# First version of a hand-synchronised embedding gather, two-layer pairwise-interaction network and MLP tower over eight batch tiles

A Trainium2 kernel in raw Bass, reviewed for correctness before it was run.

## The reference

~~~python
import numpy as np
import jax
import jax.numpy as jnp
def _softmax(x, axis=-1):
    return jax.nn.softmax(x, axis=axis)
def _gelu(x):
    return jax.nn.gelu(x, approximate=True)
def _silu(x):
    return jax.nn.silu(x)
def _sigmoid(x):
    return jax.nn.sigmoid(x)
def _layernorm(x, axis=-1, eps=1e-05):
    m = jnp.mean(x, axis=axis, keepdims=True)
    v = jnp.var(x, axis=axis, keepdims=True)
    return (x - m) / jnp.sqrt(v + eps)
def _scatter_add(tgt, idx, src, axis=0):
    return tgt.at[idx].add(src)
def _segment_sum(src, seg, n):
    return jax.ops.segment_sum(src, seg, n)
kernel_name = 'mk_dlrm_tower_d1_rec_r8_6d6032'
def setup_inputs(seed: int=0):
    np.random.seed(seed)
    _w = jnp.asarray
    def _rec_inputs():
        import jax
        import jax.numpy as jnp
        _tk = jax.random.key(seed)
        dense_ctx = jax.random.normal(jax.random.fold_in(_tk, 190), (1024, 16), jnp.float32)
        ids = jnp.stack([jax.random.randint(jax.random.fold_in(_tk, 200 + f), (1024,), 0, v, jnp.int32) for f, v in enumerate([12500, 12500, 125000, 125000, 12500, 1000, 12500, 1000, 125000, 1000, 125000, 12500, 12500, 12500, 125000, 1250, 125000, 1000, 1250, 12500, 125000, 1250, 1250, 125000, 125000, 125000, 1250, 125000, 1000, 1250, 1250, 12500, 125000, 1250, 1250, 12500, 1250, 125000, 1000])], axis=1)
        tbl_0 = 0.05 * jax.random.normal(jax.random.fold_in(_tk, 500 + 0), (12500, 16), jnp.float32)
        tbl_1 = 0.05 * jax.random.normal(jax.random.fold_in(_tk, 500 + 1), (12500, 16), jnp.float32)
        tbl_2 = 0.05 * jax.random.normal(jax.random.fold_in(_tk, 500 + 2), (125000, 16), jnp.float32)
        tbl_3 = 0.05 * jax.random.normal(jax.random.fold_in(_tk, 500 + 3), (125000, 16), jnp.float32)
        tbl_4 = 0.05 * jax.random.normal(jax.random.fold_in(_tk, 500 + 4), (12500, 16), jnp.float32)
        tbl_5 = 0.05 * jax.random.normal(jax.random.fold_in(_tk, 500 + 5), (1000, 16), jnp.float32)
        tbl_6 = 0.05 * jax.random.normal(jax.random.fold_in(_tk, 500 + 6), (12500, 16), jnp.float32)
        tbl_7 = 0.05 * jax.random.normal(jax.random.fold_in(_tk, 500 + 7), (1000, 16), jnp.float32)
        tbl_8 = 0.05 * jax.random.normal(jax.random.fold_in(_tk, 500 + 8), (125000, 16), jnp.float32)
        tbl_9 = 0.05 * jax.random.normal(jax.random.fold_in(_tk, 500 + 9), (1000, 16), jnp.float32)
        tbl_10 = 0.05 * jax.random.normal(jax.random.fold_in(_tk, 500 + 10), (125000, 16), jnp.float32)
        tbl_11 = 0.05 * jax.random.normal(jax.random.fold_in(_tk, 500 + 11), (12500, 16), jnp.float32)
        tbl_12 = 0.05 * jax.random.normal(jax.random.fold_in(_tk, 500 + 12), (12500, 16), jnp.float32)
        tbl_13 = 0.05 * jax.random.normal(jax.random.fold_in(_tk, 500 + 13), (12500, 16), jnp.float32)
        tbl_14 = 0.05 * jax.random.normal(jax.random.fold_in(_tk, 500 + 14), (125000, 16), jnp.float32)
        tbl_15 = 0.05 * jax.random.normal(jax.random.fold_in(_tk, 500 + 15), (1250, 16), jnp.float32)
        tbl_16 = 0.05 * jax.random.normal(jax.random.fold_in(_tk, 500 + 16), (125000, 16), jnp.float32)
        tbl_17 = 0.05 * jax.random.normal(jax.random.fold_in(_tk, 500 + 17), (1000, 16), jnp.float32)
        tbl_18 = 0.05 * jax.random.normal(jax.random.fold_in(_tk, 500 + 18), (1250, 16), jnp.float32)
        tbl_19 = 0.05 * jax.random.normal(jax.random.fold_in(_tk, 500 + 19), (12500, 16), jnp.float32)
        tbl_20 = 0.05 * jax.random.normal(jax.random.fold_in(_tk, 500 + 20), (125000, 16), jnp.float32)
        tbl_21 = 0.05 * jax.random.normal(jax.random.fold_in(_tk, 500 + 21), (1250, 16), jnp.float32)
        tbl_22 = 0.05 * jax.random.normal(jax.random.fold_in(_tk, 500 + 22), (1250, 16), jnp.float32)
        tbl_23 = 0.05 * jax.random.normal(jax.random.fold_in(_tk, 500 + 23), (125000, 16), jnp.float32)
        tbl_24 = 0.05 * jax.random.normal(jax.random.fold_in(_tk, 500 + 24), (125000, 16), jnp.float32)
        tbl_25 = 0.05 * jax.random.normal(jax.random.fold_in(_tk, 500 + 25), (125000, 16), jnp.float32)
        tbl_26 = 0.05 * jax.random.normal(jax.random.fold_in(_tk, 500 + 26), (1250, 16), jnp.float32)
        tbl_27 = 0.05 * jax.random.normal(jax.random.fold_in(_tk, 500 + 27), (125000, 16), jnp.float32)
        tbl_28 = 0.05 * jax.random.normal(jax.random.fold_in(_tk, 500 + 28), (1000, 16), jnp.float32)
        tbl_29 = 0.05 * jax.random.normal(jax.random.fold_in(_tk, 500 + 29), (1250, 16), jnp.float32)
        tbl_30 = 0.05 * jax.random.normal(jax.random.fold_in(_tk, 500 + 30), (1250, 16), jnp.float32)
        tbl_31 = 0.05 * jax.random.normal(jax.random.fold_in(_tk, 500 + 31), (12500, 16), jnp.float32)
        tbl_32 = 0.05 * jax.random.normal(jax.random.fold_in(_tk, 500 + 32), (125000, 16), jnp.float32)
        tbl_33 = 0.05 * jax.random.normal(jax.random.fold_in(_tk, 500 + 33), (1250, 16), jnp.float32)
        tbl_34 = 0.05 * jax.random.normal(jax.random.fold_in(_tk, 500 + 34), (1250, 16), jnp.float32)
        tbl_35 = 0.05 * jax.random.normal(jax.random.fold_in(_tk, 500 + 35), (12500, 16), jnp.float32)
        tbl_36 = 0.05 * jax.random.normal(jax.random.fold_in(_tk, 500 + 36), (1250, 16), jnp.float32)
        tbl_37 = 0.05 * jax.random.normal(jax.random.fold_in(_tk, 500 + 37), (125000, 16), jnp.float32)
        tbl_38 = 0.05 * jax.random.normal(jax.random.fold_in(_tk, 500 + 38), (1000, 16), jnp.float32)
        _rk = jax.random.fold_in(_tk, 7)
        W_top1 = 0.0606339 * jax.random.normal(jax.random.fold_in(_tk, 801), (272, 512), jnp.float32)
        W_top2 = 0.0441942 * jax.random.normal(jax.random.fold_in(_tk, 802), (512, 256), jnp.float32)
        W_top3 = 0.0625 * jax.random.normal(jax.random.fold_in(_tk, 803), (256, 1), jnp.float32)
        b_top1 = jnp.zeros((512,), jnp.float32)
        b_top2 = jnp.zeros((256,), jnp.float32)
        return (dense_ctx, ids, tbl_0, tbl_1, tbl_2, tbl_3, tbl_4, tbl_5, tbl_6, tbl_7, tbl_8, tbl_9, tbl_10, tbl_11, tbl_12, tbl_13, tbl_14, tbl_15, tbl_16, tbl_17, tbl_18, tbl_19, tbl_20, tbl_21, tbl_22, tbl_23, tbl_24, tbl_25, tbl_26, tbl_27, tbl_28, tbl_29, tbl_30, tbl_31, tbl_32, tbl_33, tbl_34, tbl_35, tbl_36, tbl_37, tbl_38, W_top1, b_top1, W_top2, b_top2, W_top3)
    dense_ctx, ids, tbl_0, tbl_1, tbl_2, tbl_3, tbl_4, tbl_5, tbl_6, tbl_7, tbl_8, tbl_9, tbl_10, tbl_11, tbl_12, tbl_13, tbl_14, tbl_15, tbl_16, tbl_17, tbl_18, tbl_19, tbl_20, tbl_21, tbl_22, tbl_23, tbl_24, tbl_25, tbl_26, tbl_27, tbl_28, tbl_29, tbl_30, tbl_31, tbl_32, tbl_33, tbl_34, tbl_35, tbl_36, tbl_37, tbl_38, W_top1, b_top1, W_top2, b_top2, W_top3 = _rec_inputs()
    def _L0_rec_setup():
        import jax, jax.numpy as jnp
        import numpy as np
        B, F0, D = (256, 39, 16)
        H1, H2 = (128, 128)
        key = jax.random.key(seed)
        k1, k2, k3 = jax.random.split(key, 3)
        x = jax.random.normal(k1, (B, F0, D), dtype=jnp.float32)
        def xavier(k, out_c, in_c):
            bound = np.sqrt(6.0 / (in_c + out_c)).astype(np.float32)
            return jax.random.uniform(k, (out_c, in_c, 1), dtype=jnp.float32, minval=-bound, maxval=bound)
        W0 = xavier(k2, H1, F0 * F0)
        W1 = xavier(k3, H2, F0 * H1)
        return {'input': x, 'W0': W0, 'W1': W1}
    _L0_rec_all = _L0_rec_setup()
    _L0_rec_in = {k: v for k, v in _L0_rec_all.items() if k in ('W0', 'W1')}
    del _L0_rec_all
    return {'dense_ctx': dense_ctx, 'ids': ids, 'tbl_0': tbl_0, 'tbl_1': tbl_1, 'tbl_2': tbl_2, 'tbl_3': tbl_3, 'tbl_4': tbl_4, 'tbl_5': tbl_5, 'tbl_6': tbl_6, 'tbl_7': tbl_7, 'tbl_8': tbl_8, 'tbl_9': tbl_9, 'tbl_10': tbl_10, 'tbl_11': tbl_11, 'tbl_12': tbl_12, 'tbl_13': tbl_13, 'tbl_14': tbl_14, 'tbl_15': tbl_15, 'tbl_16': tbl_16, 'tbl_17': tbl_17, 'tbl_18': tbl_18, 'tbl_19': tbl_19, 'tbl_20': tbl_20, 'tbl_21': tbl_21, 'tbl_22': tbl_22, 'tbl_23': tbl_23, 'tbl_24': tbl_24, 'tbl_25': tbl_25, 'tbl_26': tbl_26, 'tbl_27': tbl_27, 'tbl_28': tbl_28, 'tbl_29': tbl_29, 'tbl_30': tbl_30, 'tbl_31': tbl_31, 'tbl_32': tbl_32, 'tbl_33': tbl_33, 'tbl_34': tbl_34, 'tbl_35': tbl_35, 'tbl_36': tbl_36, 'tbl_37': tbl_37, 'tbl_38': tbl_38, 'W_top1': W_top1, 'b_top1': b_top1, 'W_top2': W_top2, 'b_top2': b_top2, 'W_top3': W_top3, 'L0_rec_W0': _L0_rec_in['W0'], 'L0_rec_W1': _L0_rec_in['W1']}
def reference(dense_ctx, ids, tbl_0, tbl_1, tbl_2, tbl_3, tbl_4, tbl_5, tbl_6, tbl_7, tbl_8, tbl_9, tbl_10, tbl_11, tbl_12, tbl_13, tbl_14, tbl_15, tbl_16, tbl_17, tbl_18, tbl_19, tbl_20, tbl_21, tbl_22, tbl_23, tbl_24, tbl_25, tbl_26, tbl_27, tbl_28, tbl_29, tbl_30, tbl_31, tbl_32, tbl_33, tbl_34, tbl_35, tbl_36, tbl_37, tbl_38, W_top1, b_top1, W_top2, b_top2, W_top3, L0_rec_W0, L0_rec_W1):
    import jax
    import jax.numpy as jnp
    def _L0_rec_ref(input, W0, W1):
        import jax, jax.numpy as jnp
        import numpy as np
        B, F0, D = (256, 39, 16)
        H1, H2 = (128, 128)
        x0 = input
        h = input
        outs = []
        for W in (W0, W1):
            Hout, P, _ = W.shape
            Hk = h.shape[1]
            Wr = W[:, :, 0].reshape(Hout, x0.shape[1], Hk)
            h = jnp.einsum('bfd,bqd,hfq->bhd', x0, h, Wr)
            outs.append(h)
        result = jnp.concatenate(outs, axis=1)
        return jnp.sum(result, axis=2)
    e = jnp.stack([tbl_0[ids[:, 0]], tbl_1[ids[:, 1]], tbl_2[ids[:, 2]], tbl_3[ids[:, 3]], tbl_4[ids[:, 4]], tbl_5[ids[:, 5]], tbl_6[ids[:, 6]], tbl_7[ids[:, 7]], tbl_8[ids[:, 8]], tbl_9[ids[:, 9]], tbl_10[ids[:, 10]], tbl_11[ids[:, 11]], tbl_12[ids[:, 12]], tbl_13[ids[:, 13]], tbl_14[ids[:, 14]], tbl_15[ids[:, 15]], tbl_16[ids[:, 16]], tbl_17[ids[:, 17]], tbl_18[ids[:, 18]], tbl_19[ids[:, 19]], tbl_20[ids[:, 20]], tbl_21[ids[:, 21]], tbl_22[ids[:, 22]], tbl_23[ids[:, 23]], tbl_24[ids[:, 24]], tbl_25[ids[:, 25]], tbl_26[ids[:, 26]], tbl_27[ids[:, 27]], tbl_28[ids[:, 28]], tbl_29[ids[:, 29]], tbl_30[ids[:, 30]], tbl_31[ids[:, 31]], tbl_32[ids[:, 32]], tbl_33[ids[:, 33]], tbl_34[ids[:, 34]], tbl_35[ids[:, 35]], tbl_36[ids[:, 36]], tbl_37[ids[:, 37]], tbl_38[ids[:, 38]]], axis=1)
    z = _L0_rec_ref(e, L0_rec_W0, L0_rec_W1)
    z = z.reshape(z.shape[0], -1)
    h = jnp.concatenate([z, dense_ctx], axis=1)
    h = jnp.maximum(h @ W_top1 + b_top1, 0.0)
    h = jnp.maximum(h @ W_top2 + b_top2, 0.0)
    y = h @ W_top3
    return y
_drawn_inputs = setup_inputs
def setup_inputs(seed=0):
    import zlib
    import numpy as np
    out = dict(_drawn_inputs(seed))
    spreads = {'b_top1': (0.0, 0.1), 'b_top2': (0.0, 0.1)}
    factors = {'tbl_0': 7.014,
     'tbl_1': 6.274,
     'tbl_2': 6.777,
     'tbl_3': 6.889,
     'tbl_4': 7.082,
     'tbl_5': 7.082,
     'tbl_6': 6.816,
     'tbl_7': 7.695,
     'tbl_8': 7.242,
     'tbl_9': 7.457,
     'tbl_10': 7.031,
     'tbl_11': 7.083,
     'tbl_12': 7.2,
     'tbl_13': 7.364,
     'tbl_14': 7.03,
     'tbl_15': 7.373,
     'tbl_16': 6.505,
     'tbl_17': 7.726,
     'tbl_18': 6.969,
     'tbl_19': 7.677,
     'tbl_20': 6.594,
     'tbl_21': 7.576,
     'tbl_22': 7.364,
     'tbl_23': 7.458,
     'tbl_24': 6.457,
     'tbl_25': 7.129,
     'tbl_26': 7.292,
     'tbl_27': 7.117,
     'tbl_28': 7.108,
     'tbl_29': 7.186,
     'tbl_30': 6.646,
     'tbl_31': 6.773,
     'tbl_32': 7.242,
     'tbl_33': 7.272,
     'tbl_34': 6.963,
     'tbl_35': 6.959,
     'tbl_36': 7.496,
     'tbl_37': 6.748,
     'tbl_38': 7.009,
     'L0_rec_W1': 8.0}
    for name, (base, spread) in spreads.items():
        noise = np.random.default_rng([zlib.crc32(name.encode()), seed]).standard_normal(out[name].shape)
        drawn = base * np.exp(spread * noise) if base else spread * noise
        out[name] = jnp.asarray(drawn.astype(out[name].dtype))
    for name, factor in factors.items():
        out[name] = (out[name] * factor).astype(out[name].dtype)
    return out
~~~

## The kernel

A first version; none has passed the check yet.

The kernel gathers 39 embedding rows per sample and splits them into three bf16 parts. One-hot matmuls then rebuild exact fp32 operands, so layer one runs over 20 cyclic shifts with symmetrised weights instead of all 1521 field pairs. Layer two contracts over the embedding dimension first, in 32-row PE tiles, and the three-layer MLP follows. Five engine programs run a software pipeline over eight tiles, ordered by explicit semaphores and using all eight PSUM banks.

~~~python
from contextlib import ExitStack
import concourse.bass as bass
from concourse import mybir
F32 = mybir.dt.float32
BF16 = mybir.dt.bfloat16
I32 = mybir.dt.int32
ALU = mybir.AluOpType
ACT = mybir.ActivationFunctionType
P = 128
PARTS = 3
SHIFTS = 3
RING = 4
BATCHES = (6, 5, 5)
def build(nc, dense, ids, tables, w_top1, b_top1, w_top2, b_top2, w_top3, w0, w1, out):
    NB, NF = ids.shape
    D = tables[0].shape[1]
    H = w0.shape[0]
    ND = dense.shape[1]
    M1, M2 = w_top2.shape
    TILES = NB // P
    KR = SHIFTS * NF
    NSHIFT = NF // 2 + 1
    CHUNKS = -(-NSHIFT // SHIFTS)
    rows = [min(SHIFTS, NSHIFT - SHIFTS * j) * NF for j in range(CHUNKS)]
    COL = 512
    SB = COL // D
    BLOCKS = P // SB
    GROUPS = P // 8
    GF = NF + 1
    PT = BLOCKS * CHUNKS
    assert NF % 2 == 1 and D == 16 and H == P and TILES % 2 == 0 and PT % RING == 0
    items = [("A", 0)]
    for c in range(BLOCKS):
        for j in range(CHUNKS):
            items.append(("B", c, j))
            if j == 2 and c + 1 < BLOCKS:
                items.append(("A", c + 1))
    NI = len(items)
    assert NI % 2 == 0
    item_at = {it: n for n, it in enumerate(items)}
    with ExitStack() as ctx:
        def sb(name, shape, dt=F32):
            return ctx.enter_context(nc.sbuf_tensor(name, shape, dt))
        def bank(name):
            return ctx.enter_context(nc.psum_tensor(name, [P, 512], F32))
        def sem(name):
            return ctx.enter_context(nc.semaphore(name))
        ident = sb("ident", [P, P])
        ident_bf = sb("ident_bf", [P, P], BF16)
        wrap = sb("wrap", [KR, 2 * NF], BF16)
        select = sb("select", [KR, CHUNKS, SHIFTS, NF], BF16)
        replicate = sb("replicate", [KR, SHIFTS, NF], BF16)
        part_no = sb("part_no", [P, 1], I32)
        odd_bit = sb("odd_bit", [P, 1], I32)
        mask = sb("mask", [P, 2])
        w0_raw = sb("w0_raw", [H, NF, NF])
        w0_cols = sb("w0_cols", [H, NF, 2 * NF])
        w0_rows = sb("w0_rows", [H, 2 * NF, NF])
        w0_pairs = sb("w0_pairs", [H, NSHIFT, NF])
        w0_t = sb("w0_t", [KR, CHUNKS, H])
        w1_raw = sb("w1_raw", [H, NF, H])
        w1_t = sb("w1_t", [P, NF, H])
        wt1 = sb("wt1", [P, 2, M1])
        wt1_dense = sb("wt1_dense", [ND, M1])
        wt2 = sb("wt2", [P, M1 // P, M2])
        wt3 = sb("wt3", [P, M2 // P])
        bt1 = sb("bt1", [P, M1 // P])
        bt2 = sb("bt2", [P, M2 // P])
        dense_in = sb("dense_in", [P, TILES, ND])
        dense_t = sb("dense_t", [ND, NB])
        idx = [sb(f"idx{p}", [P, NF], I32) for p in range(2)]
        emb = [sb(f"emb{p}", [P, NF, D]) for p in range(2)]
        begin = sb("begin", [1, 1])
        rest = sb("rest", [P, D, NF])
        split = sb("split", [P, D, PARTS, NF], BF16)
        x3 = sb("x3", [KR, P, D], BF16)
        xa = sb("xa", [KR, P, D])
        prod = sb("prod", [KR, RING, COL])
        h1 = sb("h1", [H, P, D])
        h1_t = sb("h1_t", [P, GROUPS, H])
        xd = sb("xd", [P, GROUPS, 2, GF])
        g_sb = sb("g_sb", [H, GF, P])
        z2 = sb("z2", [H, P])
        m1 = sb("m1", [P, M1 // P, P])
        m2 = sb("m2", [P, M2 // P, P])
        y = sb("y", [1, NB])
        b_ex = [bank(f"b_ex{i}") for i in range(2)]
        b_h = bank("b_h")
        b_m = bank("b_m")
        b_g = [bank(f"b_g{i}") for i in range(4)]
        s_ids = [sem(f"ids_loaded{p}") for p in range(2)]
        s_gather = [sem(f"gathered{p}") for p in range(2)]
        s_w0 = sem("w0_loaded")
        s_w1 = sem("w1_loaded")
        s_dense = sem("dense_loaded")
        s_mlpw = sem("mlp_weights_loaded")
        s_zero = sem("pool_zeroed")
        s_const = sem("pool_consts")
        s_sel = sem("select_ready")
        s_mask = sem("mask_ready")
        s_w0v = sem("w0_pairs_step")
        s_prep = sem("prep_transposed")
        s_prepped = sem("prep_copied")
        s_split = sem("split_step")
        s_t3 = sem("parts_transposed")
        s_x3 = sem("x3_ready")
        s_ex = sem("expanded")
        s_xa = sem("xa_ready")
        s_prod = sem("product_ready")
        s_l1 = sem("product_used")
        s_h1 = sem("h1_ready")
        s_ht = sem("h1_transposed")
        s_htc = sem("h1_t_ready")
        s_xt = sem("x_transposed")
        s_xd = sem("xd_ready")
        s_g = sem("g_done")
        s_gc = sem("g_ready")
        s_l2 = sem("layer2_done")
        s_z2 = sem("z2_ready")
        s_m1 = sem("mlp1_done")
        s_m1c = sem("m1_ready")
        s_m2 = sem("mlp2_done")
        s_m2c = sem("m2_ready")
        s_m3 = sem("mlp3_done")
        s_y = sem("y_ready")
        s_out = sem("out_stored")
        block = ctx.enter_context(nc.Block())
        prep = [("w0", 0, 4), ("w0", 4, CHUNKS - 4), ("dense", 0, 4), ("dense", 4, 4)]
        prep += [("w1", f, min(4, NF - f)) for f in range(0, NF, 4)]
        def over_tiles(eng, tile, last):
            tile(0, 0, False, False)
            tile(1, 1, True, False)
            with eng.Fori(1, TILES // 2) as u:
                tile(2 * u, 0, True, True)
                tile(2 * u + 1, 1, True, True)
            last()
        @block.sync
        def _(sp):
            def load_ids(t, par, has1, has2):
                if has2:
                    sp.wait_ge(s_gather[par], (t - par) * (8 * NF))
                sp.dma_start(idx[par][:, :], ids[bass.ds(t * P, P), :]).then_inc(s_ids[par], 16)
            load_ids(0, 0, False, False)
            sp.dma_start(w0_raw[:, :, :], w0.rearrange("h (f q) o -> h f (q o)", f=NF)).then_inc(s_w0, 16)
            load_ids(1, 1, True, False)
            sp.dma_start(dense_in[:, :, :], dense.rearrange("(t p) n -> p t n", p=P)).then_inc(s_dense, 16)
            sp.dma_start(w1_raw[:, :, :], w1.rearrange("h (f q) o -> h f (q o)", f=NF)).then_inc(s_w1, 16)
            sp.dma_start(wt1[:, :, :], w_top1[0:2 * P, :].rearrange("(k p) n -> p k n", p=P)).then_inc(s_mlpw, 16)
            sp.dma_start(wt1_dense[:, :], w_top1[2 * P:2 * P + ND, :]).then_inc(s_mlpw, 16)
            sp.dma_start(wt2[:, :, :], w_top2.rearrange("(k p) n -> p k n", p=P)).then_inc(s_mlpw, 16)
            with nc.allow_non_contiguous_dma(reason="biases and the last layer, 1024 numbers, one per partition"):
                sp.dma_start(bt1[:, :], b_top1.rearrange("(k p) -> p k", p=P)).then_inc(s_mlpw, 16)
                sp.dma_start(bt2[:, :], b_top2.rearrange("(k p) -> p k", p=P)).then_inc(s_mlpw, 16)
                sp.dma_start(wt3[:, :], w_top3.rearrange("(k p) n -> p (k n)", p=P)).then_inc(s_mlpw, 16)
            with sp.Fori(1, TILES // 2) as u:
                load_ids(2 * u, 0, True, True)
                load_ids(2 * u + 1, 1, True, True)
            sp.wait_ge(s_y, TILES)
            sp.dma_start(out.rearrange("n o -> o n"), y[:, :]).then_inc(s_out, 16)
            sp.wait_ge(s_out, 16)
        @block.gpsimd
        def _(pool):
            pool.memset(ident[:, :], 0.0).then_inc(s_zero, 1)
            pool.memset(wrap[:, :], 0.0).then_inc(s_zero, 1)
            pool.iota(part_no[:, :], pattern=[[0, 1]], base=0, channel_multiplier=1).then_inc(s_const, 1)
            pool.wait_ge(s_zero, 2)
            pool.affine_select(out=ident[:, :], in_=ident[:, :], compare_op=ALU.not_equal, fill=1.0, base=0,
                               pattern=[[-1, P]], channel_multiplier=1).then_inc(s_const, 1)
            for n, m in enumerate((-1, 0, 1, 2)):
                if n:
                    pool.wait_ge(s_const, n + 2)
                pool.affine_select(out=wrap[:, :], in_=wrap[:, :], compare_op=ALU.not_equal, fill=1.0,
                                   base=-NF * m, pattern=[[-1, 2 * NF]], channel_multiplier=1).then_inc(s_const, 1)
            def gather(t, par, has1, has2):
                if has2:
                    pool.wait_ge(s_split, 4 * t - 4)
                pool.wait_ge(s_ids[par], (t - par) * 8 + 16)
                pool.memset(begin[:, :], 0.0)
                for f in range(NF):
                    pool.indirect_dma_start(emb[par][:, f, :], None, tables[f],
                                            bass.IndirectOffsetOnAxis(ap=idx[par][:, f:f + 1], axis=0)
                                            ).then_inc(s_gather[par], 16)
            over_tiles(pool, gather, lambda: None)
        @block.vector
        def _(dve):
            dve.wait_ge(s_const, 6)
            dve.tensor_copy(ident_bf[:, :], ident[:, :]).then_inc(s_sel, 1)
            for j in range(CHUNKS):
                for s in range(SHIFTS):
                    k = SHIFTS * j + s
                    if k <= NF:
                        dve.tensor_copy(select[:, j, s, :], wrap[:, k:k + NF]).then_inc(s_sel, 1)
            for s in range(SHIFTS):
                dve.tensor_copy(replicate[:, s, :], wrap[:, 0:NF]).then_inc(s_sel, 1)
            dve.tensor_single_scalar(odd_bit[:, :], part_no[:, :], D, op=ALU.bitwise_and).then_inc(s_mask, 1)
            dve.wait_ge(s_mask, 1)
            dve.tensor_single_scalar(mask[:, 0:1], odd_bit[:, :], 0, op=ALU.is_equal).then_inc(s_mask, 1)
            dve.tensor_single_scalar(mask[:, 1:2], odd_bit[:, :], D, op=ALU.is_equal).then_inc(s_mask, 1)
            dve.wait_ge(s_mask, 3)
            for c in range(2):
                dve.tensor_copy(xd[:, :, c, NF], mask[:, c:c + 1].broadcast_to([P, GROUPS])).then_inc(s_mask, 1)
            dve.wait_ge(s_w0, 16)
            dve.tensor_copy(w0_cols[:, :, 0:NF], w0_raw[:, :, :]).then_inc(s_w0v, 1)
            dve.tensor_copy(w0_cols[:, :, NF:2 * NF], w0_raw[:, :, :]).then_inc(s_w0v, 1)
            dve.tensor_copy(w0_rows[:, 0:NF, :], w0_raw[:, :, :]).then_inc(s_w0v, 1)
            dve.tensor_copy(w0_rows[:, NF:2 * NF, :], w0_raw[:, :, :]).then_inc(s_w0v, 1)
            dve.wait_ge(s_w0v, 4)
            fc = w0_cols[:, :, :].rearrange("h f q -> h (f q)")
            fr = w0_rows[:, :, :].rearrange("h f q -> h (f q)")
            dve.tensor_copy(w0_pairs[:, 0, :], fc[:, 0:(2 * NF + 1) * (NF - 1) + 1:2 * NF + 1]).then_inc(s_w0v, 1)
            for k in range(1, NSHIFT):
                a = fc[:, k:k + (2 * NF + 1) * (NF - 1) + 1:2 * NF + 1]
                b = fr[:, NF * k:NF * k + (NF + 1) * (NF - 1) + 1:NF + 1]
                dve.tensor_tensor(w0_pairs[:, k, :], a, b, ALU.add).then_inc(s_w0v, 1)
            def split_parts(t, par, has1):
                x = emb[par][:, :, :].rearrange("p f d -> p d f")
                dve.wait_ge(s_gather[par], (t - par) * (8 * NF) + 16 * NF)
                if has1:
                    dve.wait_ge(s_t3, 2 * t)
                dve.tensor_copy(split[:, :, 0, :], x).then_inc(s_split, 1)
                dve.wait_ge(s_split, 4 * t + 1)
                dve.tensor_tensor(rest[:, :, :], x, split[:, :, 0, :], ALU.subtract).then_inc(s_split, 1)
                dve.wait_ge(s_split, 4 * t + 2)
                dve.tensor_copy(split[:, :, 1, :], rest[:, :, :]).then_inc(s_split, 1)
                dve.wait_ge(s_split, 4 * t + 3)
                dve.tensor_tensor(split[:, :, 2, :], rest[:, :, :], split[:, :, 1, :], ALU.subtract).then_inc(s_split, 1)
            def mlp2_out(t):
                dve.wait_ge(s_m2, t + 1)
                for k in range(M2 // P):
                    i = dve.tensor_scalar(m2[:, k, :], b_m[:, k * P:(k + 1) * P], bt2[:, k:k + 1], 0.0, ALU.add, ALU.max)
                i.then_inc(s_m2c, 1)
            def mlp3_out(t):
                dve.wait_ge(s_m3, t + 1)
                dve.tensor_copy(y[:, bass.ds(t * P, P)], b_m[0:1, 0:P]).then_inc(s_y, 1)
            def products(t, c, has1):
                for j in range(CHUNKS):
                    n, it = c * CHUNKS + j, item_at[("B", c, j)]
                    if j == 0:
                        dve.wait_ge(s_xa, BLOCKS * t + c + 1)
                    dve.wait_ge(s_ex, NI * t + it + 1)
                    if has1 or n >= RING:
                        dve.wait_ge(s_l1, PT * t + n - RING + 1)
                    K = rows[j]
                    dve.tensor_tensor(prod[0:K, n % RING, :], xa[0:K, c * SB:(c + 1) * SB, :].rearrange("k b d -> k (b d)"),
                                      b_ex[it % 2][0:K, :], ALU.mult).then_inc(s_prod, 1)
            def spread_x(t, has1):
                for k in range(2):
                    dve.wait_ge(s_xt, 2 * t + k + 1)
                    src = b_g[2 + k][:, 0:8 * NF].rearrange("p (g f) -> p g f", f=NF)
                    for c in range(2):
                        i = dve.tensor_scalar(xd[:, 8 * k:8 * k + 8, c, 0:NF], src, mask[:, c:c + 1], None, ALU.mult)
                    i.then_inc(s_xd, 1)
            def tile(t, par, has1, has2, more=True):
                products(t, 0, has1)
                if has2:
                    mlp2_out(t - 2)
                products(t, 1, has1)
                if has2:
                    mlp3_out(t - 2)
                products(t, 2, has1)
                products(t, 3, has1)
                if more:
                    split_parts(t + 1, 1 - par, True)
                spread_x(t, has1)
            split_parts(0, 0, False)
            tile(0, 0, False, False)
            tile(1, 1, True, False)
            with dve.Fori(1, TILES // 2 - 1) as u:
                tile(2 * u, 0, True, True)
                tile(2 * u + 1, 1, True, True)
            tile(TILES - 2, 0, True, True)
            tile(TILES - 1, 1, True, True, more=False)
            for t in (TILES - 2, TILES - 1):
                mlp2_out(t)
                mlp3_out(t)
        @block.scalar
        def _(act):
            for k, (kind, a, n) in enumerate(prep):
                act.wait_ge(s_prep, k + 1)
                if kind == "w0":
                    act.activation(w0_t[:, a:a + n, :], b_g[k % 4][0:KR, 0:n * P].rearrange("p (j h) -> p j h", h=P),
                                   ACT.Copy).then_inc(s_prepped, 1)
                elif kind == "dense":
                    act.activation(dense_t[:, a * P:(a + n) * P], b_g[k % 4][0:ND, 0:n * P], ACT.Copy).then_inc(s_prepped, 1)
                else:
                    act.activation(w1_t[:, a:a + n, :], b_g[k % 4][:, 0:n * P].rearrange("p (j h) -> p j h", h=P),
                                   ACT.Copy).then_inc(s_prepped, 1)
            act.wait_ge(s_mlpw, 96)
            def copy_x3(t, has1):
                for k in range(2):
                    act.wait_ge(s_t3, 2 * t + k + 1)
                    act.activation(x3[:, :, 8 * k:8 * k + 8].rearrange("p b d -> p d b"), b_g[k][0:KR, :].bitcast(BF16).rearrange("p (d b) -> p d b", b=P),
                                   ACT.Copy).then_inc(s_x3, 1)
            def copy_xa(t, c, has1):
                act.wait_ge(s_ex, NI * t + item_at[("A", c)] + 1)
                if has1:
                    act.wait_ge(s_prod, PT * t)
                act.activation(xa[:, c * SB:(c + 1) * SB, :], b_ex[item_at[("A", c)] % 2][0:KR, :].rearrange("p (b d) -> p b d", d=D),
                               ACT.Copy).then_inc(s_xa, 1)
            def copy_h1(t, c):
                act.wait_ge(s_l1, PT * t + CHUNKS * (c + 1))
                act.activation(h1[:, c * SB:(c + 1) * SB, :], b_h[:, :].rearrange("p (b d) -> p b d", d=D),
                               ACT.Copy).then_inc(s_h1, 1)
            def copy_h1_t(t, k):
                act.wait_ge(s_ht, 4 * t + k + 1)
                act.activation(h1_t[:, 4 * k:4 * k + 4, :], b_g[(2 + k) % 4][:, :].rearrange("p (g h) -> p g h", h=H),
                               ACT.Copy).then_inc(s_htc, 1)
            def copy_g(t, b):
                g0, n = sum(BATCHES[:b]), BATCHES[b]
                act.wait_ge(s_g, 3 * t + b + 1)
                for s in range(4):
                    dst = g_sb[:, :, :].rearrange("q f (g s c) -> q g s c f", s=4, c=2)[:, g0:g0 + n, s]
                    src = b_g[s][:, 0:n * 2 * GF].rearrange("q (g c f) -> q g c f", c=2, f=GF)
                    act.activation(dst, src, ACT.Copy).then_inc(s_gc, 1)
            def mlp1_out(t):
                act.wait_ge(s_m1, t + 1)
                for k in range(M1 // P):
                    i = act.activation(m1[:, k, :], b_m[:, k * P:(k + 1) * P], ACT.Relu, bias=bt1[:, k:k + 1])
                i.then_inc(s_m1c, 1)
            def copy_z2(t):
                act.wait_ge(s_l2, t + 1)
                act.activation(z2[:, :], b_m[:, 0:P], ACT.Copy).then_inc(s_z2, 1)
            def tile(t, par, has1, has2):
                copy_x3(t, has1)
                if has2:
                    mlp1_out(t - 2)
                if has1:
                    copy_h1_t(t - 1, 0)
                    copy_h1_t(t - 1, 1)
                copy_xa(t, 0, has1)
                if has1:
                    copy_h1_t(t - 1, 2)
                    copy_h1_t(t - 1, 3)
                for c in range(BLOCKS - 1):
                    copy_xa(t, c + 1, has1)
                    copy_h1(t, c)
                    if has1:
                        copy_g(t - 1, c)
                if has1:
                    copy_z2(t - 1)
                copy_h1(t, BLOCKS - 1)
            def tail():
                t = TILES - 1
                mlp1_out(t - 1)
                for k in range(4):
                    copy_h1_t(t, k)
                for b in range(3):
                    copy_g(t, b)
                copy_z2(t)
                mlp1_out(t)
            over_tiles(act, tile, tail)
        @block.tensor
        def _(pe):
            pe.wait_ge(s_const, 2)
            for k, (kind, a, n) in enumerate(prep):
                if k >= 4:
                    pe.wait_ge(s_prepped, k - 3)
                if kind == "w0":
                    pe.wait_ge(s_w0v, 4 + NSHIFT)
                if kind == "dense":
                    pe.wait_ge(s_dense, 16)
                if kind == "w1":
                    pe.wait_ge(s_w1, 16)
                for i in range(n):
                    dst = b_g[k % 4][:, i * P:(i + 1) * P]
                    if kind == "w0":
                        r = rows[a + i]
                        m = pe.transpose(dst[0:r, :], w0_pairs[:, :, :].rearrange("h k f -> h (k f)")[:, (a + i) * KR:(a + i) * KR + r], ident[:, :])
                    elif kind == "dense":
                        m = pe.transpose(dst[0:ND, :], dense_in[:, a + i, :], ident[:, :])
                    else:
                        m = pe.transpose(dst, w1_raw[:, a + i, :], ident[:, :])
                m.then_inc(s_prep, 1)
            pe.wait_ge(s_sel, 1 + CHUNKS * SHIFTS + SHIFTS)
            pe.wait_ge(s_prepped, len(prep))
            pe.wait_ge(s_mlpw, 96)
            pe.wait_ge(s_mask, 5)
            def transpose_parts(t, has1, has2):
                pe.wait_ge(s_split, 4 * t + 4)
                if has2:
                    pe.wait_ge(s_gc, 12 * (t - 1))
                elif has1:
                    pass
                for k in range(2):
                    for i in range(8):
                        dst = b_g[k][0:KR, :].bitcast(BF16)[:, i * P:(i + 1) * P]
                        m = pe.transpose(dst, split[:, 8 * k + i, :, :].rearrange("p a f -> p (a f)"), ident_bf[:, :])
                    m.then_inc(s_t3, 1)
            def transpose_h1(t, k):
                for i in range(4):
                    g = 4 * k + i
                    src = h1[:, 8 * g:8 * g + 8, :].rearrange("q b d -> q (b d)")
                    m = pe.transpose(b_g[(2 + k) % 4][:, i * P:(i + 1) * P], src, ident[:, :])
                m.then_inc(s_ht, 1)
            def expand(t, n, has1):
                it = items[n]
                if n < 2:
                    if n == 0:
                        pe.wait_ge(s_x3, 2 * t + 2)
                    if has1:
                        pe.wait_ge(s_prod, PT * t)
                else:
                    old = items[n - 2]
                    if old[0] == "A":
                        pe.wait_ge(s_xa, BLOCKS * t + old[1] + 1)
                    else:
                        pe.wait_ge(s_prod, PT * t + old[1] * CHUNKS + old[2] + 1)
                c = it[1]
                w = replicate[:, :, :] if it[0] == "A" else select[:, it[2], :, :]
                K = KR if it[0] == "A" else rows[it[2]]
                pe.matmul(b_ex[n % 2][0:K, :], w.rearrange("p s f -> p (s f)")[:, 0:K],
                          x3[:, c * SB:(c + 1) * SB, :].rearrange("p b d -> p (b d)"),
                          start=True, stop=True).then_inc(s_ex, 1)
            def layer1(t, c, j, has1):
                n = c * CHUNKS + j
                if j == 0 and (has1 or c):
                    pe.wait_ge(s_h1, BLOCKS * t + c)
                pe.wait_ge(s_prod, PT * t + n + 1)
                K = rows[j]
                pe.matmul(b_h[:, :], w0_t[0:K, j, :], prod[0:K, n % RING, :],
                          start=(j == 0), stop=(j == CHUNKS - 1)).then_inc(s_l1, 1)
            def contract_d(t, b):
                if b == 0:
                    pe.wait_ge(s_htc, 4 * t + 4)
                    pe.wait_ge(s_xd, 2 * t + 2)
                else:
                    pe.wait_ge(s_gc, 12 * t + 4 * b)
                g0 = sum(BATCHES[:b])
                for g in range(BATCHES[b]):
                    for s in range(4):
                        r = slice(32 * s, 32 * s + 32)
                        m = pe.matmul(b_g[s][:, g * 2 * GF:(g + 1) * 2 * GF], h1_t[r, g0 + g, :],
                                      xd[r, g0 + g, :, :].rearrange("p c f -> p (c f)"), start=True, stop=True)
                m.then_inc(s_g, 1)
            def layer2(t, first):
                pe.wait_ge(s_gc, 12 * t + 12)
                if not first:
                    pe.wait_ge(s_y, t)
                for f in range(NF):
                    m = pe.matmul(b_m[:, 0:P], w1_t[:, f, :], g_sb[:, f, :], start=(f == 0), stop=(f == NF - 1))
                m.then_inc(s_l2, 1)
            def mlp1(t):
                pe.wait_ge(s_z2, t + 1)
                for k in range(M1 // P):
                    o, cols = b_m[:, k * P:(k + 1) * P], slice(k * P, (k + 1) * P)
                    pe.matmul(o, wt1[:, 0, cols], g_sb[:, NF, :], start=True, stop=False)
                    pe.matmul(o, wt1[:, 1, cols], z2[:, :], start=False, stop=False)
                    m = pe.matmul(o, wt1_dense[:, cols], dense_t[:, bass.ds(t * P, P)], start=False, stop=True)
                m.then_inc(s_m1, 1)
            def mlp2(t):
                pe.wait_ge(s_m1c, t + 1)
                for k in range(M2 // P):
                    for i in range(M1 // P):
                        m = pe.matmul(b_m[:, k * P:(k + 1) * P], wt2[:, i, k * P:(k + 1) * P], m1[:, i, :],
                                      start=(i == 0), stop=(i == M1 // P - 1))
                m.then_inc(s_m2, 1)
            def mlp3(t):
                pe.wait_ge(s_m2c, t + 1)
                for i in range(M2 // P):
                    m = pe.matmul(b_m[0:1, 0:P], wt3[:, i:i + 1], m2[:, i, :], start=(i == 0), stop=(i == M2 // P - 1))
                m.then_inc(s_m3, 1)
            def transpose_x(t):
                for k in range(2):
                    for i in range(8):
                        g = 8 * k + i
                        src = xa[0:NF, 8 * g:8 * g + 8, :].rearrange("f b d -> f (b d)")
                        m = pe.transpose(b_g[2 + k][:, i * NF:(i + 1) * NF], src, ident[0:NF, 0:NF])
                    m.then_inc(s_xt, 1)
            def tile(t, par, has1, has2):
                transpose_parts(t, has1, has2)
                if has2:
                    mlp1(t - 2)
                if has1:
                    pe.wait_ge(s_h1, BLOCKS * t)
                    pe.wait_ge(s_xd, 2 * t)
                    transpose_h1(t - 1, 0)
                    transpose_h1(t - 1, 1)
                for n in range(2):
                    expand(t, n, has1)
                if has1:
                    transpose_h1(t - 1, 2)
                    transpose_h1(t - 1, 3)
                for n in range(2, NI + 2):
                    if n < NI:
                        expand(t, n, has1)
                    if n == NI and has1:
                        layer2(t - 1, not has2)
                    done = items[n - 2]
                    if done[0] == "B":
                        _, c, j = done
                        layer1(t, c, j, has1)
                        if j == CHUNKS - 1 and c < BLOCKS - 1:
                            if has2 and c == 0:
                                mlp2(t - 2)
                            if has2 and c == 1:
                                mlp3(t - 2)
                            if has1:
                                contract_d(t - 1, c)
                transpose_x(t)
            def tail():
                t = TILES - 1
                mlp1(t - 1)
                pe.wait_ge(s_h1, BLOCKS * (t + 1))
                pe.wait_ge(s_xd, 2 * t + 2)
                for k in range(4):
                    transpose_h1(t, k)
                mlp2(t - 1)
                contract_d(t, 0)
                mlp3(t - 1)
                contract_d(t, 1)
                contract_d(t, 2)
                layer2(t, False)
                mlp1(t)
                mlp2(t)
                mlp3(t)
            over_tiles(pe, tile, tail)
TABLES = [f"tbl_{f}" for f in range(39)]
_INS = ["dense_ctx", "ids"] + TABLES + ["W_top1", "b_top1", "W_top2", "b_top2", "W_top3", "L0_rec_W0", "L0_rec_W1"]
def kernel(**inputs):
    import numpy as _np
    import concourse.bacc as _bacc
    from concourse import mybir as _mybir
    from concourse.bass_utils import run_bass_kernel_spmd as _run
    nc = _bacc.Bacc("TRN2", target_bir_lowering=False, num_devices=1)
    arrays, a = {}, {}
    for name in _INS:
        x = _np.ascontiguousarray(inputs[name])
        arrays[f"in_{name}"] = x
        a[name] = nc.dram_tensor(f"in_{name}", x.shape, _mybir.dt.from_np(x.dtype), kind="ExternalInput").ap()
    n = inputs["ids"].shape[0]
    out = nc.dram_tensor("out_y", (n, 1), _mybir.dt.float32, kind="ExternalOutput").ap()
    build(nc, a["dense_ctx"], a["ids"], [a[t] for t in TABLES], a["W_top1"], a["b_top1"], a["W_top2"], a["b_top2"],
          a["W_top3"], a["L0_rec_W0"], a["L0_rec_W1"], out)
    r = _run(nc, [arrays], core_ids=[0])
    return r.results[0]["out_y"]
~~~

## The check

The check is the build for the chip, then a run in the instruction-level simulator with its race detector on. The run must end, and the outputs must be finite and agree with the reference within bounds. The ways it can end:

A. it passes
B. a data race: two accesses to the same memory (SBUF, PSUM or DRAM) that nothing orders, a PSUM bank conflict among them
C. a semaphore race: a wait that different increments can meet, or an increment or clear that is not ordered with a wait and can change what the wait sees
D. deadlock or hang: instructions wait on each other for ever, whether the build finds the cycle, the simulator stops, or the run times out
E. NaN or inf turns up in an output or on the way
F. wrong values: finite, but they differ from the reference by more than the check allows
G. a read of memory that was never written or still holds another tile's data, or an access out of bounds
H. the build refuses the kernel: no space, an operand or instruction that the hardware rules do not allow, or a check of the builder such as low-precision accumulation
I. the chip stops the program with an error

## The review, before the run

Constants: TILES=8, KR=117, NSHIFT=20, CHUNKS=7, BLOCKS=4, PT=28, NI=32. `rows` is 117 six times and then 78.

**Least trusted place: the prep copies.** Item k=1 is `("w0", 4, CHUNKS - 4)`, chunks 4, 5 and 6. For chunk 6, `r = rows[a + i]` is 78, so `pe.transpose(dst[0:r, :], ...)` writes partitions 0-77 of `b_g[1]`, columns 256-383.

ScalarE then copies `b_g[k % 4][0:KR, 0:n * P]`, which is partitions 0-116 and columns 0-383. Partitions 78-116 of the last 128 columns have had no writer: this is the first use of `b_g[1]`, and nothing clears PSUM. The simulator holds NaN there.

The values land in `w0_t[78:117, 6, :]`. `layer1` slices `w0_t[0:K, j, :]` with K=78, so the final answer never uses them. The read itself still covers 39 x 128 never-written words. A simulator that checks operands stops here, early in the run.

The other copies read only what was written. Dense uses `[0:ND]`, `copy_x3` and `copy_xa` read 117 written rows, and `copy_g` reads n·80 ≤ 480 written columns.

**PSUM ordering.**
- `b_ex`: item n waits for item n-2 to be consumed (`s_xa` or `s_prod`). Items 0 and 1 wait for `s_prod` ≥ 28t. Safe.
- `b_h`: j=0 waits `s_h1` ≥ 4t+c. Safe.
- `b_m`: the chain layer2, z2, mlp1, m1, mlp2, m2, mlp3, y, next layer2 is closed by `s_z2`, `s_m1c`, `s_m2c` and `s_y`. Safe.
- `b_g`: `transpose_x(t)` follows `layer2(t-1)`, which waits `s_gc` ≥ 12t. `transpose_h1` into banks 2 and 3 waits `s_xd` ≥ 2t. Into banks 0 and 1 it follows `expand(t, 0)`, which waits `s_x3`. Safe.
- `contract_d` gives each 32-row tile its own bank. This respects the Trainium skill's PSUM page, where two row tiles writing one bank and quadrant collide.
- Accumulation groups within a bank are sequential, so clearing written-bits on `start` harms nothing.

**SBUF reuse.**
- `prod` waits `s_l1` ≥ 28t+n-3, which is the layer-one matmul four back.
- Rewriting `xa` needs `s_prod` ≥ 28t and the new expand, which PE issues after `transpose_x`.
- `split` waits `s_t3` ≥ 2t.
- `emb` waits `s_split` ≥ 4t-4, and `idx` waits for the complete earlier gather.
- `h1`, `h1_t`, `g_sb`, `z2`, `m1` and `m2` are each rewritten after a PE signal that follows their last read.
- `begin` is rewritten by Pool with no semaphore; nobody reads it and the engine is the same, but no wait or drain orders the repeated memsets.

**Counts.** `s_const` reaches 6, `s_sel` 25, `s_mask` 5, `s_w0v` 24 and `s_mlpw` 96. Each gather adds 39·16 = 624, matching `(t - par) * (8 * NF) + 16 * NF`. DVE's shorter loop covers tiles 2-5, and tiles 6 and 7 are unrolled.

**Deadlock.** Item 12 (A2) needs ScalarE past `copy_g(t-1, 0)`. PE issues that contraction at n=10, before expand 12 and before expand 14 waits on the copy. The other blocks follow the same pattern, and the tail orders agree. No cycle found.

**Layout and numerics.** `wrap` covers every multiple of 39 from -39 to 78. The `w0_cols` stride 79 and `w0_rows` stride 40 give W[f,(f+k)%39] and its mirror. Shifts 1-19 cover each unordered pair once because 39 is odd. Bit 4 of the partition is sample parity, matching `xd`, and its extra column yields the layer-one sum. Three bf16 parts hold an fp32 mantissa, and the remaining work is fp32.

**Build.** SBUF use is about 172 KiB per partition, under the skill's SBUF page figure of about 208 usable. Smaller doubts are the fp32 matmul at partition 96, the `(k n)` merge on `w_top3`, and `broadcast_to`.

The unwritten PSUM rows are the main suspicion that no line closes. If the tool reports the NaN value rather than the read, E is the label. If only final outputs are checked, it passes.

Chances: A 16%, B 6%, C 2%, D 2%, E 17%, F 3%, G 43%, H 10%, I 1%.

Forecast: G

## The result

The version read memory that it had not written, or went out of bounds.

~~~text
RuntimeError: Attempt to read data for psum tensor b_g1 (id: 6) accessed memory that's partially uninitialized
~~~

## The repair

A later version passed the same check. Against the failing version:

~~~diff
--- before.py
+++ after.py
@@ -70,7 +70,7 @@
         dense_t = sb("dense_t", [ND, NB])
         idx = [sb(f"idx{p}", [P, NF], I32) for p in range(2)]
         emb = [sb(f"emb{p}", [P, NF, D]) for p in range(2)]
-        begin = sb("begin", [1, 1])
+        begun = sb("begun", [1, 1])
         rest = sb("rest", [P, D, NF])
         split = sb("split", [P, D, PARTS, NF], BF16)
         x3 = sb("x3", [KR, P, D], BF16)
@@ -90,6 +90,7 @@
         b_g = [bank(f"b_g{i}") for i in range(4)]
         s_ids = [sem(f"ids_loaded{p}") for p in range(2)]
         s_gather = [sem(f"gathered{p}") for p in range(2)]
+        s_begun = sem("gather_begun")
         s_w0 = sem("w0_loaded")
         s_w1 = sem("w1_loaded")
         s_dense = sem("dense_loaded")
@@ -125,7 +126,7 @@
         s_y = sem("y_ready")
         s_out = sem("out_stored")
         block = ctx.enter_context(nc.Block())
-        prep = [("w0", 0, 4), ("w0", 4, CHUNKS - 4), ("dense", 0, 4), ("dense", 4, 4)]
+        prep = [("w0", 0, 4), ("w0", 4, CHUNKS - 5), ("w0", CHUNKS - 1, 1), ("dense", 0, 4), ("dense", 4, 4)]
         prep += [("w1", f, min(4, NF - f)) for f in range(0, NF, 4)]
         def over_tiles(eng, tile, last):
             tile(0, 0, False, False)
@@ -175,7 +176,9 @@
                 if has2:
                     pool.wait_ge(s_split, 4 * t - 4)
                 pool.wait_ge(s_ids[par], (t - par) * 8 + 16)
-                pool.memset(begin[:, :], 0.0)
+                if has1:
+                    pool.wait_ge(s_begun, t)
+                pool.tensor_tensor(begun[:, :], ident[0:1, 0:1], ident[0:1, 0:1], ALU.add).then_inc(s_begun, 1)
                 for f in range(NF):
                     pool.indirect_dma_start(emb[par][:, f, :], None, tables[f],
                                             bass.IndirectOffsetOnAxis(ap=idx[par][:, f:f + 1], axis=0)
@@ -278,7 +281,7 @@
             for k, (kind, a, n) in enumerate(prep):
                 act.wait_ge(s_prep, k + 1)
                 if kind == "w0":
-                    act.activation(w0_t[:, a:a + n, :], b_g[k % 4][0:KR, 0:n * P].rearrange("p (j h) -> p j h", h=P),
+                    act.activation(w0_t[0:rows[a], a:a + n, :], b_g[k % 4][0:rows[a], 0:n * P].rearrange("p (j h) -> p j h", h=P),
                                    ACT.Copy).then_inc(s_prepped, 1)
                 elif kind == "dense":
                     act.activation(dense_t[:, a * P:(a + n) * P], b_g[k % 4][0:ND, 0:n * P], ACT.Copy).then_inc(s_prepped, 1)
~~~

## Which parts matter

Each of these was run through the same check:

- only the part of the repair at lines 93 to 93 (from `s_w0 = sem("w0_loaded")`) of the failing version: read memory that it had not written, or went out of bounds, as before
- only the part of the repair at lines 128 to 128 (from `prep = [("w0", 0, 4), ("w0", 4, CHUNKS - 4), ("dense", 0, 4), ("dense"`) of the failing version: read memory that it had not written, or went out of bounds, as before
- only the part of the repair at lines 281 to 281 (from `act.activation(w0_t[:, a:a + n, :], b_g[k % 4][0:KR, 0:n * P].rearrang`) of the failing version: read memory that it had not written, or went out of bounds, as before
- the repair without its part at lines 128 to 128 (from `prep = [("w0", 0, 4), ("w0", 4, CHUNKS - 4), ("dense", 0, 4), ("dense"`) of the failing version: read memory that it had not written, or went out of bounds, as before
- the repair without its part at lines 281 to 281 (from `act.activation(w0_t[:, a:a + n, :], b_g[k % 4][0:KR, 0:n * P].rearrang`) of the failing version: read memory that it had not written, or went out of bounds, as before

## Why

**The fault.** `NF` is 39, so `KR = SHIFTS * NF` is 117 and `NSHIFT = NF // 2 + 1` is 20. With three shifts to a chunk there are seven chunks, and the last holds two shifts: `rows` is 117 six times and then 78.

The second preparation item is `("w0", 4, CHUNKS - 4)`, which is chunks 4, 5 and 6 in bank `b_g[1]`. TensorE writes each chunk with `dst[0:r, :]`, where `r = rows[a + i]`. Chunks 4 and 5 fill partitions 0-116 of columns 0-255. Chunk 6 fills only partitions 0-77 of columns 256-383.

ScalarE waits for `s_prep` to reach 2 and then copies `b_g[k % 4][0:KR, 0:n * P]` with k=1 and n=3. That is 117 partitions by 384 columns, or 44,928 words. Partitions 78-116 of columns 256-383, 39 x 128 = 4,992 words, had no writer. This is the first use of `b_g[1]`, and nothing clears PSUM beforehand.

The tool's message fits: `b_g1` "accessed memory that's partially uninitialized". The wait is in order; only the rectangle is too large. The other reads of that bank, in the `w1` copies, `copy_x3`, `copy_h1_t` and `copy_g`, cover only what was written.

**What removes it.** Two edits act together.

- The list becomes `("w0", 4, CHUNKS - 5), ("w0", CHUNKS - 1, 1)`, so the short chunk 6 is an item of its own, with a bank of its own.
- The copy becomes `w0_t[0:rows[a], a:a + n, :]` from `b_g[k % 4][0:rows[a], 0:n * P]`, so each item reads the row count of its first chunk. After the split every chunk of an item has that count: 117, 117 and 78.

The runs show that each needs the other. With only the list changed, chunk 6 sits alone in `b_g[2]` (k=2), and `0:KR` still reads 39 rows that nothing wrote. With only the copy changed, the item still starts at a=4, `rows[4]` is 117, and the rectangle is unchanged. Each edit alone failed as before, and so did the full repair with either one removed.

**Cure or silence.** It is a cure. The copy now reads exactly what the transposes wrote. `w0_t[78:117, 6, :]` is then never written, but `layer1` takes `w0_t[0:K, j, :]` with K = `rows[6]` = 78, so nothing reads it. The extra item needs no other edit: `k % 4`, `k - 3` and `len(prep)` follow the list, which grows from 14 to 15 items.

**What has nothing to do with it.** The renaming of `begin` to `begun`, the semaphore `s_begun`, and the Pool `tensor_tensor` with its wait do not touch PSUM. The semaphore line alone left the failure as before.

**What is not settled.** The two `w0` edits without the `begun` lines were not run. The failing version stopped at the PSUM read, so no run shows whether the old `pool.memset(begin[:, :], 0.0)`, repeated without a semaphore, would have been refused later.

## On a chip

Probably no harm on a chip: the stale rows would land in `w0_t[78:117, 6, :]`, and `layer1` reads only partitions 0-77 of that chunk. This rests on the code and on the Trainium skill's PSUM page, which says that the first kernel in a fresh process reads zeros and that nothing resets PSUM data within a process, so the read would return zeros or leftover words; no chip run is shown.

## The review in hindsight

The review named the fault and its letter. The deciding step set the writer's extent beside the reader's: "chunk 6, `r = rows[a + i]` is 78" against a copy of "partitions 0-116 and columns 0-383". It then noted that this is the bank's first use and that nothing clears PSUM, and counted the 39 x 128 words.

It also kept two questions apart. It saw that `layer1` never uses the stray values, and still judged that the read itself would be refused; the tool did exactly that, and in the bank the review named. Its statement that the other PSUM copies read only what was written, with four of them checked by name, left this one read as the only candidate for an unwritten read.

Its remark on `begin`, that "nobody reads it and the engine is the same", does not show that the rewrite is safe. The repair rewrote those lines, but no run shows whether they mattered.

## What to carry to other kernels

When one copy evacuates several PSUM results at once, compare its rectangle with the union of the writes, and do so for the last, shorter piece as well as the full ones. A copy that reads unwritten PSUM words fails the check even when later code slices the values away. When the short piece shares a batch with full ones, shrinking the copy by the batch's first piece is not enough, and neither is splitting the batch while the copy keeps the full height: here each edit alone still failed.
